# Pairing of PSUM products with vector work in the transformed 17-tap convolution, within the hand-ordered schedule of the two-layer GNN kernel

A Trainium2 kernel in Tile, reviewed for correctness before it was run.

## The reference

~~~python
import numpy as np
import jax
import jax.numpy as jnp
def _softmax(x, axis=-1):
    return jax.nn.softmax(x, axis=axis)
def _gelu(x):
    return jax.nn.gelu(x, approximate=True)
def _silu(x):
    return jax.nn.silu(x)
def _sigmoid(x):
    return jax.nn.sigmoid(x)
def _layernorm(x, axis=-1, eps=1e-5):
    m = jnp.mean(x, axis=axis, keepdims=True)
    v = jnp.var(x, axis=axis, keepdims=True)
    return (x - m) / jnp.sqrt(v + eps)
def _scatter_add(tgt, idx, src, axis=0):
    return tgt.at[idx].add(src)
def _segment_sum(src, seg, n):
    return jax.ops.segment_sum(src, seg, n)
kernel_name = 'mk_adj_resnorm_d2_adj_256_caf652'
def setup_inputs(seed: int = 0):
    np.random.seed(seed)
    _w = jnp.asarray
    def _rec_inputs():
        import jax
        import jax.numpy as jnp
        _gk = jax.random.key(seed)
        x = 7.22e-05 + 1 * jax.random.normal(jax.random.fold_in(_gk, 1), (64, 256, 256), jnp.float32)
        _a = jax.random.bernoulli(jax.random.fold_in(_gk, 2), 0.125, (64, 256, 256))
        _a = jnp.logical_or(_a, jnp.swapaxes(_a, -1, -2))
        _a = jnp.logical_or(_a, jnp.eye(256, dtype=bool))
        _af = _a.astype(jnp.float32)
        adj = _af
        return x, adj
    x, adj = _rec_inputs()
    def _L0_gnn_setup():
        import jax, jax.numpy as jnp
        import numpy as np
        from jax import lax
        DIM = 256
        EPS = 1e-05
        def _bn(h, g, b, m, v):
            scale = g / jnp.sqrt(v + EPS)
            return h * scale[None, :, None] + (b - m * scale)[None, :, None]
        def _conv1d(h, w, pad):
            return lax.conv_general_dilated(h, w, window_strides=(1,), padding=[(pad, pad)], dimension_numbers=('NCH', 'OIH', 'NCH'))
        key = jax.random.key(seed)
        ks = jax.random.split(key, 16)
        bs, n, d = (16, 2048, DIM)
        s = 0.05
        return {'x': jax.random.normal(ks[0], (bs, n, d), jnp.float32), 'mask': jnp.ones((bs, n, n), jnp.float32), 'w_se': jax.random.normal(ks[1], (3, d), jnp.float32) * s, 'b_se': jnp.zeros((3,), jnp.float32), 'conv1_w': jax.random.normal(ks[2], (d, d, 1), jnp.float32) * s, 'bn1_g': jnp.ones((d,), jnp.float32), 'bn1_b': jnp.zeros((d,), jnp.float32), 'bn1_m': jnp.zeros((d,), jnp.float32), 'bn1_v': jnp.ones((d,), jnp.float32), 'conv2_w': jax.random.normal(ks[3], (d, d, 17), jnp.float32) * s, 'bn2_g': jnp.ones((d,), jnp.float32), 'bn2_b': jnp.zeros((d,), jnp.float32), 'bn2_m': jnp.zeros((d,), jnp.float32), 'bn2_v': jnp.ones((d,), jnp.float32), 'w_msg': jax.random.normal(ks[4], (d, d), jnp.float32) * s, 'b_msg': jnp.zeros((d,), jnp.float32), 'w_ih': jax.random.normal(ks[5], (3 * d, 2 * d), jnp.float32) * s, 'b_ih': jnp.zeros((3 * d,), jnp.float32), 'w_hh': jax.random.normal(ks[6], (3 * d, d), jnp.float32) * s, 'b_hh': jnp.zeros((3 * d,), jnp.float32)}
    _L0_gnn_all = _L0_gnn_setup()
    _L0_gnn_in = {k: v for k, v in _L0_gnn_all.items() if k in ('w_se', 'b_se', 'conv1_w', 'bn1_g', 'bn1_b', 'bn1_m', 'bn1_v', 'conv2_w', 'bn2_g', 'bn2_b', 'bn2_m', 'bn2_v', 'w_msg', 'b_msg', 'w_ih', 'b_ih', 'w_hh', 'b_hh', )}
    del _L0_gnn_all
    def _L1_gnn_setup():
        import jax, jax.numpy as jnp
        import numpy as np
        B, K, H = (32, 1024, 256)
        LN_EPS = 1e-05
        def layer_norm(x, gamma, beta):
            mu = jnp.mean(x, axis=-1, keepdims=True)
            var = jnp.mean(jnp.square(x - mu), axis=-1, keepdims=True)
            return (x - mu) * jax.lax.rsqrt(var + LN_EPS) * gamma + beta
        key = jax.random.key(seed)
        k1, k2, k3, k4 = jax.random.split(key, 4)
        x = jax.random.normal(k1, (B, K, H), dtype=jnp.float32)
        adj = jax.random.uniform(k2, (B, K, K), dtype=jnp.float32)
        s = 1.0 / np.sqrt(H)
        W_rel = jax.random.normal(k3, (H, H), dtype=jnp.float32) * s
        b_rel = jnp.zeros((H,), dtype=jnp.float32)
        W_root = jax.random.normal(k4, (H, H), dtype=jnp.float32) * s
        ln_gamma = jnp.ones((H,), dtype=jnp.float32)
        ln_beta = jnp.zeros((H,), dtype=jnp.float32)
        return {'x': x, 'adj': adj, 'W_rel': W_rel, 'b_rel': b_rel, 'W_root': W_root, 'ln_gamma': ln_gamma, 'ln_beta': ln_beta}
    _L1_gnn_all = _L1_gnn_setup()
    _L1_gnn_in = {k: v for k, v in _L1_gnn_all.items() if k in ('W_rel', 'b_rel', 'W_root', 'ln_gamma', 'ln_beta', )}
    del _L1_gnn_all
    return {
        "x": x,
        "adj": adj,
        "L0_gnn_w_se": _L0_gnn_in["w_se"],
        "L0_gnn_b_se": _L0_gnn_in["b_se"],
        "L0_gnn_conv1_w": _L0_gnn_in["conv1_w"],
        "L0_gnn_bn1_g": _L0_gnn_in["bn1_g"],
        "L0_gnn_bn1_b": _L0_gnn_in["bn1_b"],
        "L0_gnn_bn1_m": _L0_gnn_in["bn1_m"],
        "L0_gnn_bn1_v": _L0_gnn_in["bn1_v"],
        "L0_gnn_conv2_w": _L0_gnn_in["conv2_w"],
        "L0_gnn_bn2_g": _L0_gnn_in["bn2_g"],
        "L0_gnn_bn2_b": _L0_gnn_in["bn2_b"],
        "L0_gnn_bn2_m": _L0_gnn_in["bn2_m"],
        "L0_gnn_bn2_v": _L0_gnn_in["bn2_v"],
        "L0_gnn_w_msg": _L0_gnn_in["w_msg"],
        "L0_gnn_b_msg": _L0_gnn_in["b_msg"],
        "L0_gnn_w_ih": _L0_gnn_in["w_ih"],
        "L0_gnn_b_ih": _L0_gnn_in["b_ih"],
        "L0_gnn_w_hh": _L0_gnn_in["w_hh"],
        "L0_gnn_b_hh": _L0_gnn_in["b_hh"],
        "L1_gnn_W_rel": _L1_gnn_in["W_rel"],
        "L1_gnn_b_rel": _L1_gnn_in["b_rel"],
        "L1_gnn_W_root": _L1_gnn_in["W_root"],
        "L1_gnn_ln_gamma": _L1_gnn_in["ln_gamma"],
        "L1_gnn_ln_beta": _L1_gnn_in["ln_beta"],
    }
def reference(x, adj, L0_gnn_w_se, L0_gnn_b_se, L0_gnn_conv1_w, L0_gnn_bn1_g, L0_gnn_bn1_b, L0_gnn_bn1_m, L0_gnn_bn1_v, L0_gnn_conv2_w, L0_gnn_bn2_g, L0_gnn_bn2_b, L0_gnn_bn2_m, L0_gnn_bn2_v, L0_gnn_w_msg, L0_gnn_b_msg, L0_gnn_w_ih, L0_gnn_b_ih, L0_gnn_w_hh, L0_gnn_b_hh, L1_gnn_W_rel, L1_gnn_b_rel, L1_gnn_W_root, L1_gnn_ln_gamma, L1_gnn_ln_beta):
    import jax
    import jax.numpy as jnp
    def _L0_gnn_ref(x, mask, w_se, b_se, conv1_w, bn1_g, bn1_b, bn1_m, bn1_v, conv2_w, bn2_g, bn2_b, bn2_m, bn2_v, w_msg, b_msg, w_ih, b_ih, w_hh, b_hh):
        import jax, jax.numpy as jnp
        import numpy as np
        from jax import lax
        DIM = 256
        EPS = 1e-05
        def _bn(h, g, b, m, v):
            scale = g / jnp.sqrt(v + EPS)
            return h * scale[None, :, None] + (b - m * scale)[None, :, None]
        def _conv1d(h, w, pad):
            return lax.conv_general_dilated(h, w, window_strides=(1,), padding=[(pad, pad)], dimension_numbers=('NCH', 'OIH', 'NCH'))
        d = x.shape[-1]
        xc = jnp.transpose(x, (0, 2, 1))
        h = _bn(_conv1d(xc, conv1_w, 0), bn1_g, bn1_b, bn1_m, bn1_v)
        h = jax.nn.relu(h)
        h = _bn(_conv1d(h, conv2_w, 8), bn2_g, bn2_b, bn2_m, bn2_v)
        x_conv = jnp.transpose(jax.nn.relu(h + xc), (0, 2, 1))
        s = x @ w_se.T + b_se
        sq = jnp.sum(s * s, axis=-1)
        dist = sq[:, :, None] + sq[:, None, :] - 2.0 * jnp.einsum('bnd,bmd->bnm', s, s)
        A = jnp.exp(-dist) * mask
        msg = jax.nn.relu(x @ w_msg.T + b_msg)
        x_nmp = jnp.einsum('bnm,bmd->bnd', A, msg)
        x_in = jnp.concatenate([x_conv, x_nmp], axis=-1)
        gi = x_in @ w_ih.T + b_ih
        gh = x @ w_hh.T + b_hh
        gi_r, gi_z, gi_n = (gi[..., :d], gi[..., d:2 * d], gi[..., 2 * d:])
        gh_r, gh_z, gh_n = (gh[..., :d], gh[..., d:2 * d], gh[..., 2 * d:])
        r = jax.nn.sigmoid(gi_r + gh_r)
        z = jax.nn.sigmoid(gi_z + gh_z)
        nn_ = jnp.tanh(gi_n + r * gh_n)
        return (1.0 - z) * nn_ + z * x
    def _L1_gnn_ref(x, adj, W_rel, b_rel, W_root, ln_gamma, ln_beta):
        import jax, jax.numpy as jnp
        import numpy as np
        B, K, H = (32, 1024, 256)
        LN_EPS = 1e-05
        def layer_norm(x, gamma, beta):
            mu = jnp.mean(x, axis=-1, keepdims=True)
            var = jnp.mean(jnp.square(x - mu), axis=-1, keepdims=True)
            return (x - mu) * jax.lax.rsqrt(var + LN_EPS) * gamma + beta
        h = layer_norm(x, ln_gamma, ln_beta)
        agg = jnp.einsum('bij,bjh->bih', adj, h)
        conv = jnp.einsum('bkh,ho->bko', agg, W_rel) + b_rel + jnp.einsum('bkh,ho->bko', h, W_root)
        return x + jax.nn.relu(conv)
    x = _layernorm(x + _L0_gnn_ref(x, adj, L0_gnn_w_se, L0_gnn_b_se, L0_gnn_conv1_w, L0_gnn_bn1_g, L0_gnn_bn1_b, L0_gnn_bn1_m, L0_gnn_bn1_v, L0_gnn_conv2_w, L0_gnn_bn2_g, L0_gnn_bn2_b, L0_gnn_bn2_m, L0_gnn_bn2_v, L0_gnn_w_msg, L0_gnn_b_msg, L0_gnn_w_ih, L0_gnn_b_ih, L0_gnn_w_hh, L0_gnn_b_hh), axis=-1)
    x = _layernorm(x + _L1_gnn_ref(x, adj, L1_gnn_W_rel, L1_gnn_b_rel, L1_gnn_W_root, L1_gnn_ln_gamma, L1_gnn_ln_beta), axis=-1)
    return x
~~~

## The kernel before

This version deadlocked:

~~~text
DeadlockException: Deadlock detected!
Tile adj_2191 (needed by I-2192, InstDMACopy from kernel.py::435) is waiting for a slot of tag 'adj' (without tag= or offset=, a tile's tag is its name) of pool 'work' (bufs=4); all of that tag's slots are held by adj_1338, adj_1516, adj_1751, adj_1970.
Tile ps_nmp_2126 (needed by I-2127, InstMatmult from kernel.py::487) is waiting for a slot of tag 'ps' of pool 'psum' (bufs=8); all of that tag's slots are held by ps_k1_2003, ps_k1_2106, ps_k2_2004, ps_k2_2107, ps_k3_2005, ps_k3_2108, ps_out_2066, ps_out_2070.
If the tiles on a line above must be live at the same time, raise bufs= for their tag or give some of them another tag.
  line 719, in kernel: with tile.TileContext(nc) as tc:
~~~

~~~python
import math
from contextlib import ExitStack
import numpy as np
import concourse.bass as bass
import concourse.tile as tile
from concourse import mybir
from concourse.masks import make_identity
from concourse._compat import with_exitstack
F32 = mybir.dt.float32
AF = mybir.ActivationFunctionType
ALU = mybir.AluOpType
P = 128
B, N, D = 64, 256, 256
C = D // P
TAPS, PAD = 17, 8
EPS = 1e-5
R_MSG, R_REL, R_GAMMA, R_BETA, R_IH, R_HH = 0, 256, 512, 768, 1024, 1792
R_ALL = 2560
M, T = 16, 32
BG = 8
NB = B // BG
PI = math.pi
def leaf_angles(phi, m):
    if m == 1:
        return [phi]
    return leaf_angles(phi / 2, m // 2) + leaf_angles(phi / 2 + PI, m // 2)
V, U, S, S2, SLOTS = 0, 16, 32, 40, 48
HP_LEN = 4 * C * BG * (M + 1)
PE_WEIGHT = 0.15
FRONT = 42.0
LEAVES = [(V + k, V + 8 + k, a) for k, a in enumerate(leaf_angles(PI / 2, 8))]
LEAVES += [(U + 8 + k, U + 12 + k, a) for k, a in enumerate(leaf_angles(PI / 2, 4))]
LEAVES += [(U + 4 + k, U + 6 + k, a) for k, a in enumerate(leaf_angles(PI / 2, 2))]
LEAVES += [(U + 2, U + 3, PI / 2)]
NM = 3 * len(LEAVES) + 3
def tap_matrix():
    k = np.arange(TAPS)
    cols = []
    for _, _, a in LEAVES:
        c, d = np.cos(k * a) / (T / 2), -np.sin(k * a) / (T / 2)
        cols += [c, d - c, c + d]
    cols += [np.ones(TAPS) / T, (-1.0) ** k / T, np.zeros(TAPS)]
    return np.stack(cols, 1).astype(np.float32)
def quarter(th):
    q = th >= PI / 2
    a = th - PI / 2 if q else th
    return math.tan(a), math.cos(a), q
@with_exitstack
def gnn_two_layers(
    ctx: ExitStack,
    tc: tile.TileContext,
    x: bass.AP,
    adjT: bass.AP,
    w1T: bass.AP,
    w2T: bass.AP,
    wseT: bass.AP,
    wmsgT: bass.AP,
    wihT: bass.AP,
    whhT: bass.AP,
    wrel: bass.AP,
    wroot: bass.AP,
    chan: bass.AP,
    rows: bass.AP,
    bse: bass.AP,
    out: bass.AP,
):
    nc = tc.nc
    const = ctx.enter_context(tc.tile_pool(name="const", bufs=1))
    work = ctx.enter_context(tc.tile_pool(name="work", bufs=2))
    psum = ctx.enter_context(tc.tile_pool(name="psum", bufs=8, space=bass.MemoryType.PSUM))
    def bank(name):
        return psum.tile([P, 512], F32, tag="ps", name=name)
    def stt(o, in0, s, in1, op0=ALU.mult, op1=ALU.add):
        nc.vector.scalar_tensor_tensor(o, in0, s, in1, op0=op0, op1=op1)
    ident = const.tile([P, P], F32)
    make_identity(nc, ident)
    mhalf = const.tile([P, 8], F32)
    nc.vector.memset(mhalf, -0.5)
    ones = const.tile([P, P], F32)
    nc.vector.memset(ones, 1.0)
    tm = tap_matrix()
    tb = np.zeros((2 * TAPS, 2 * NM), np.float32)
    tb[:TAPS, :NM] = tm
    tb[TAPS:, NM:] = tm
    tb_dram = nc.inline_tensor(tb, name="tap_matrix")
    ab = np.zeros((4, 2), np.float32)
    ab[:3, 0] = 1.0
    ab[3, 1] = 1.0
    ab_dram = nc.inline_tensor(ab, name="last_row_one")
    def x_by_tiles(b, q):
        t = work.tile([P, 4, D], F32, tag="xb", name="xb")
        nc.sync.dma_start(
            out=t, in_=x[b * BG:(b + 1) * BG].rearrange("g (t j) d -> (g t) j d", j=M)[:, 4 * q:4 * q + 4, :])
        return t
    def weight(src, k, n, name, eng, at=None):
        t = const.tile([P, k // P, n], F32, name=name) if at is None else at
        eng.dma_start(out=t, in_=src.rearrange("(c p) n -> p c n", p=P))
        return t
    w1 = weight(w1T, D, D, "w1", nc.scalar)
    chan_sb = const.tile([P, 8, C], F32)
    nc.scalar.dma_start(out=chan_sb, in_=chan)
    tap_sb = const.tile([2 * TAPS, 2 * NM], F32)
    nc.scalar.dma_start(out=tap_sb, in_=tb_dram.ap())
    lone = const.tile([4, 2], F32)
    nc.scalar.dma_start(out=lone, in_=ab_dram.ap())
    wms = const.tile([P, C, D + 4], F32)
    nc.vector.memset(wms[:, :, D + 3:], 0.0)
    nc.scalar.dma_start(out=wms[:, :, :D], in_=wmsgT.rearrange("(c p) n -> p c n", p=P))
    nc.scalar.dma_start(out=wms[:, :, D:D + 3], in_=wseT.rearrange("(c p) n -> p c n", p=P))
    bse_row = const.tile([P, 3], F32)
    nc.scalar.dma_start(out=bse_row, in_=bse.rearrange("r o -> o r").to_broadcast([P, 3]))
    bmsg = const.tile([P, D], F32)
    nc.scalar.dma_start(out=bmsg, in_=rows[:, R_MSG:R_MSG + D].to_broadcast([P, D]))
    brel = const.tile([P, D], F32)
    nc.scalar.dma_start(out=brel, in_=rows[:, R_REL:R_REL + D].to_broadcast([P, D]))
    brzn = const.tile([P, 4 * D], F32)
    nc.scalar.dma_start(out=brzn[:, :3 * D], in_=rows[:, R_IH:R_IH + 3 * D].to_broadcast([P, 3 * D]))
    nc.scalar.dma_start(out=brzn[:, 3 * D:], in_=rows[:, R_HH + 2 * D:R_HH + 3 * D].to_broadcast([P, D]))
    bhh = work.tile([P, 2 * D], F32, tag="rz", name="bhh")
    nc.scalar.dma_start(out=bhh, in_=rows[:, R_HH:R_HH + 2 * D].to_broadcast([P, 2 * D]))
    nc.vector.tensor_add(brzn[:, :2 * D], brzn[:, :2 * D], bhh)
    gb = const.tile([P, 2, C], F32)
    nc.scalar.dma_start(out=gb, in_=rows[:, R_GAMMA:R_GAMMA + 2 * D].rearrange("o (v c p) -> p (o v) c", p=P, c=C))
    bn_scale, bn_shift = [], []
    for i in range(2):
        g_, b_, m_, v_ = (chan_sb[:, 4 * i + j, :] for j in range(4))
        sc = const.tile([P, C], F32, name=f"bnsc{i}")
        sh = const.tile([P, C], F32, name=f"bnsh{i}")
        tmp = const.tile([P, C], F32, name=f"bntmp{i}")
        nc.gpsimd.tensor_scalar_add(tmp, v_, EPS)
        nc.gpsimd.tensor_tensor(sc, tmp, mhalf[:, :C], ALU.pow)
        nc.vector.tensor_mul(sc, sc, g_)
        nc.vector.tensor_mul(sh, m_, sc)
        nc.vector.tensor_sub(sh, b_, sh)
        bn_scale.append(sc)
        bn_shift.append(sh)
    bn2_row = const.tile([P, 2, D], F32)
    for i, v in enumerate((bn_scale[1], bn_shift[1])):
        ps = bank("ps_row")
        for c in range(C):
            dg = work.tile([P, P], F32, tag="dg", name="dg", bufs=1)
            nc.vector.tensor_scalar(dg, ident, v[:, c:c + 1], None, ALU.mult)
            nc.tensor.matmul(ps[:, c * P:(c + 1) * P], ones, dg, start=True, stop=True)
        nc.scalar.copy(bn2_row[:, i, :], ps[:, :D])
    w2m = tc.dram_tile([NM, C, P, D], F32, name="w2m")
    def filters():
        scale = bn2_row[:2 * NM, 0, :].unsqueeze(1).to_broadcast([2 * NM, 2, D])
        for c in range(C):
            for p0 in range(0, P // 2, 8):
                wt = work.tile([2 * TAPS, 8, D], F32, tag="xc", name="wt", bufs=3)
                for h in range(2):
                    q = p0 + h * P // 2
                    src = w2T[c, q:q + 8].rearrange("p k o -> k p o")
                    nc.sync.dma_start(out=wt[h * TAPS:h * TAPS + 16], in_=src[:16])
                    nc.sync.dma_start(out=wt[h * TAPS + 16:(h + 1) * TAPS], in_=src[16:])
                for k in range(0, 8, 4):
                    wo = work.tile([2 * NM, 4, D], F32, tag="rz", name="wo")
                    for j in range(0, 4, 2):
                        ps = bank("ps_w")
                        nc.tensor.matmul(ps[:2 * NM], tap_sb, wt[:, k + j:k + j + 2, :].rearrange("k p o -> k (p o)"),
                                         start=True, stop=True)
                        pv, wv = ps[:2 * NM].rearrange("f (p o) -> f p o", p=2), wo[:, j:j + 2, :]
                        if j == 0:
                            nc.vector.tensor_mul(wv, pv, scale)
                        else:
                            nc.scalar.copy(wv, pv)
                            nc.gpsimd.tensor_mul(wv, wv, scale)
                    for h in range(2):
                        q = p0 + h * P // 2 + k
                        nc.sync.dma_start(out=w2m[:, c, q:q + 4, :], in_=wo[h * NM:(h + 1) * NM])
                    yield
    XF = const.tile([P, S2 * D + 2 * HP_LEN], F32)
    X = XF[:, :SLOTS * D].rearrange("p (s e) -> p s e", e=D)
    HP = [XF[:, S2 * D + h * HP_LEN:S2 * D + (h + 1) * HP_LEN].rearrange("p (j c g k) -> p j c g k", j=4, c=C, g=BG)
          for h in range(2)]
    XC = {}
    def sl(a, n, step=1):
        return X[:, a:a + n] if step == 1 else X[:, a:a + (n - 1) * step + 1:step]
    def cost(n):
        return 0.15 + 0.265 * n
    def halves(base, n, size, second):
        v = X[:, base:base + n * size].rearrange("p (n s) e -> p n s e", s=size)
        return v[:, :, size // 2:, :] if second else v[:, :, :size // 2, :]
    def temps(a, n, size):
        return X[:, a:a + n * size].rearrange("p (n s) e -> p n s e", s=size)
    def split(re, im, size, phis, tmp):
        h, n = size // 2, len(phis)
        t_re, t_im = tmp, tmp + n * h
        cs = []
        for k, phi in enumerate(phis):
            tan, c, turned = quarter(phi / 2)
            cs.append(c)
            br, bi = sl(re + k * size + h, h), sl(im + k * size + h, h)
            tr, ti = sl(t_re + k * h, h), sl(t_im + k * h, h)
            if turned:
                stt(tr, br, -tan, bi, op1=ALU.subtract)
                yield cost(h)
                stt(ti, bi, -tan, br)
            else:
                stt(tr, bi, -tan, br)
                yield cost(h)
                stt(ti, br, tan, bi)
            yield cost(h)
        k = 0
        while k < n:
            m = k
            while m < n and abs(cs[m] - cs[k]) < 1e-12:
                m += 1
            for base, t in ((re, t_re), (im, t_im)):
                a = halves(base + k * size, m - k, size, False)
                b = halves(base + k * size, m - k, size, True)
                tt = temps(t + k * h, m - k, h)
                stt(b, tt, -cs[k], a)
                yield cost((m - k) * h)
                stt(a, tt, cs[k], a)
                yield cost((m - k) * h)
            k = m
    def merge(re, im, size, phis, scales, tmp, new):
        h, n = size // 2, len(phis)
        t_re, t_im = tmp, tmp + n * h
        same = all(abs(x0 - x1) < 1e-12 for s0, s1 in scales for x0, x1 in zip(s0, s1))
        for base, t in ((re, t_re), (im, t_im)):
            a, b = halves(base, n, size, False), halves(base, n, size, True)
            tt = temps(t, n, h)
            if same:
                nc.vector.tensor_sub(tt, a, b)
                yield cost(n * h)
                nc.vector.tensor_add(a, a, b)
                yield cost(n * h)
                continue
            assert n == 1 and h % 2 == 0
            for j in range(2):
                rho = scales[0][1][j] / scales[0][0][j]
                a2, b2 = sl(base + j, h // 2, 2), sl(base + h + j, h // 2, 2)
                stt(sl(t + j, h // 2, 2), b2, -rho, a2)
                yield cost(h // 2)
                stt(a2, b2, rho, a2)
                yield cost(h // 2)
        for k, phi in enumerate(phis):
            tan, c, turned = quarter(phi / 2)
            hr, hi = sl(re + k * size + h, h), sl(im + k * size + h, h)
            dr, di = sl(t_re + k * h, h), sl(t_im + k * h, h)
            if turned:
                stt(hr, dr, -tan, di)
                yield cost(h)
                stt(hi, di, -tan, dr, op1=ALU.subtract)
            else:
                stt(hr, di, tan, dr)
                yield cost(h)
                stt(hi, dr, -tan, di)
            yield cost(h)
            new.append(scales[k][0] + [c * s for s in scales[k][0]])
    def tree(phi, size):
        levels = [[phi]]
        while size > 2:
            levels.append([a for p_ in levels[-1] for a in (p_ / 2, p_ / 2 + PI)])
            size //= 2
        return levels
    TREES = [(V, V + 8, 8), (U + 8, U + 12, 4), (U + 4, U + 6, 2)]
    def split_all(re, im, size, tmp):
        for phis in tree(PI / 2, size):
            yield from split(re, im, size, phis, tmp)
            size //= 2
    def merge_all(re, im, size, tmp, result):
        levels = tree(PI / 2, size)
        scales = [[1.0] for _ in range(size)]
        s = 2
        for phis in reversed(levels):
            new = []
            yield from merge(re, im, s, phis, [(scales[2 * k], scales[2 * k + 1]) for k in range(len(phis))], tmp, new)
            scales = new
            s *= 2
        result.append(scales[0])
    def butterflies(pairs):
        for o, a, b, n, add in pairs:
            (nc.vector.tensor_add if add else nc.vector.tensor_sub)(sl(o, n), sl(a, n), sl(b, n))
            yield cost(n)
    def split_u():
        yield from butterflies([
            (S2, U, U + 8, 8, True), (U + 8, U, U + 8, 8, False),
            (U, S2, S2 + 4, 4, True), (U + 4, S2, S2 + 4, 4, False),
            (S2, U, U + 2, 2, True), (U + 2, U, U + 2, 2, False),
            (U, S2, S2 + 1, 1, True), (U + 1, S2, S2 + 1, 1, False)])
        for re, im, size in TREES[:0:-1]:
            yield from split_all(re, im, size, S2)
        yield from butterflies([(S2, U + 8, U + 12, 4, True), (S2 + 4, U + 4, U + 6, 2, True),
                                (S2 + 6, U + 2, U + 3, 1, True)])
    def load_w(first, n):
        t = work.tile([P, 3, C, D], F32, tag="w2", name="w2")
        nc.sync.dma_start(out=t[:, :n], in_=w2m[first:first + n].rearrange("f c p o -> p f c o"))
        return t
    def product(ps, slot, w, m):
        for c in range(C):
            nc.tensor.matmul(ps, X[:, slot, c * P:(c + 1) * P], w[:, m, c, :], start=(c == 0), stop=(c == C - 1))
    def products(first, sums):
        p1, p2, p3 = bank("ps_k1"), bank("ps_k2"), bank("ps_k3")
        re, im, _ = LEAVES[first]
        for k in range(2):
            w = load_w(3 * (first + k), 3)
            at = slice(k * D, (k + 1) * D)
            product(p1[:, at], sums + k, w, 0)
            product(p2[:, at], re + k, w, 1)
            product(p3[:, at], im + k, w, 2)
        def take():
            k1 = sl(sums, 2).rearrange("p s e -> p (s e)")
            nc.scalar.copy(k1, p1)
            nc.vector.tensor_sub(sl(re, 2).rearrange("p s e -> p (s e)"), k1, p3)
            nc.vector.tensor_add(sl(im, 2).rearrange("p s e -> p (s e)"), k1, p2)
        return take
    def last_products():
        w = load_w(3 * 14, 3)
        wr = load_w(3 * 15, 2)
        p1, p2, p3 = bank("ps_k1"), bank("ps_k2"), bank("ps_k3")
        product(p1[:, :D], S2 + 6, w, 0)
        product(p1[:, D:], U + 2, w, 1)
        product(p2[:, :D], U + 3, w, 2)
        product(p3[:, :D], U, wr, 0)
        product(p3[:, D:], U + 1, wr, 1)
        def take():
            nc.scalar.copy(X[:, S2 + 6, :], p1[:, :D])
            nc.scalar.copy(X[:, U + 1, :], p3[:, D:])
            nc.vector.tensor_sub(X[:, U + 2, :], X[:, S2 + 6, :], p2[:, :D])
            nc.vector.tensor_add(X[:, U + 3, :], X[:, S2 + 6, :], p1[:, D:])
            nc.vector.tensor_add(X[:, U, :], p3[:, :D], bn2_row[:, 1, :])
        return take
    def beside(makes, vector, total):
        spent, take = 0.0, None
        for i, make in enumerate(makes):
            new = make()
            yield PE_WEIGHT * 5.2
            if take:
                take()
                yield 2 * cost(2)
            take = new
            while spent < total * (i + 1) / len(makes):
                t = next(vector, None)
                if t is None:
                    break
                spent += t
                yield t
        for t in vector:
            yield t
        take()
        yield 2 * cost(2)
    def conv(b):
        for h in range(2):
            e = 0 if h == 0 else M
            nc.gpsimd.memset(HP[h][:, :, :, :, e:e + 1], 0.0)
        for q in (0, 2, 1, 3):
            xb = x_by_tiles(b, q)
            xTc = work.tile([P, C, 512], F32, tag="xTc", name="xTc", bufs=1)
            for c in range(C):
                ps = bank("ps_xTc")
                for j in range(4):
                    nc.tensor.transpose(ps[:, j * P:(j + 1) * P], xb[:, j, c * P:(c + 1) * P], ident)
                nc.scalar.copy(xTc[:, c, :], ps)
            yield PE_WEIGHT
            hp = HP[0] if q >= 2 else HP[1]
            at = 1 if q >= 2 else 0
            for o in range(C):
                ps = bank("ps_c1")
                for c in range(C):
                    nc.tensor.matmul(ps, w1[:, c, o * P:(o + 1) * P], xTc[:, c, :], start=(c == 0), stop=(c == C - 1))
                nc.scalar.activation(hp[:, :, o, :, at:at + M], ps.rearrange("p (j g t) -> p j g t", j=4, g=BG),
                                     AF.Relu, bias=bn_shift[0][:, o:o + 1], scale=bn_scale[0][:, o:o + 1])
                yield PE_WEIGHT * 1.7
            def fold(r0, hp):
                hv = hp.rearrange("p j c g k -> p (j c g) k")
                for first, op in ((V + r0, ALU.subtract), (U + r0, ALU.add)):
                    nc.vector.tensor_tensor(sl(first, 4).rearrange("p s (r t) -> p (s r) t", t=M),
                                            hv[:, :, 0:M], hv[:, :, 1:M + 1], op)
                    yield cost(4)
            yield from fold((4 * q + PAD) % M, hp)
        yield from split_all(*TREES[0], S)
        yield from butterflies([(S, V, V + 8, 8, True)])
        yield from beside([lambda k=k: products(k, S + k) for k in range(0, 8, 2)], split_u(), 22.0)
        scales = []
        yield from beside([lambda k=k: products(k, S2 + k - 8) for k in range(8, 14, 2)] + [last_products],
                          merge_all(*TREES[0], S, scales), 28.0)
        yield from merge_all(*TREES[1], S2, scales)
        yield from merge_all(*TREES[2], S2, scales)
        sv, s8, s4 = scales
        yield from butterflies([(S2, U, U + 1, 1, True), (S2 + 1, U, U + 1, 1, False),
                                (U, S2, U + 2, 2, True), (U + 2, S2, U + 2, 2, False)])
        for j in range(2):
            stt(sl(S2 + j, 2, 2), sl(U + 4 + j, 2, 2), s4[j], sl(U + j, 2, 2))
            yield cost(2)
            stt(sl(S2 + 4 + j, 2, 2), sl(U + 4 + j, 2, 2), -s4[j], sl(U + j, 2, 2))
            yield cost(2)
        for j in range(4):
            stt(sl(U + j, 2, 4), sl(U + 8 + j, 2, 4), s8[j], sl(S2 + j, 2, 4))
            yield cost(2)
            stt(sl(U + 8 + j, 2, 4), sl(U + 8 + j, 2, 4), -s8[j], sl(S2 + j, 2, 4))
            yield cost(2)
        for j in range(8):
            stt(sl(V + j, 2, 8), sl(V + j, 2, 8), sv[j], sl(U + j, 2, 8))
            yield cost(2)
        xcs = [work.tile([P, C, 4, N], F32, tag="xc", name="xc", bufs=3) for _ in range(2)]
        def channels(q):
            for o in range(C):
                ps = bank("ps_xc")
                for j in range(4):
                    nc.tensor.transpose(ps[:, j * P:(j + 1) * P], X[:, V + 4 * q + j, o * P:(o + 1) * P], ident)
                pv = ps.rearrange("p (j g t) -> p j g t", j=4, g=BG)
                for h in range(2):
                    nc.scalar.activation(
                        xcs[h][:, o].rearrange("p g (t j) -> p j g t", j=M)[:, 4 * q:4 * q + 4],
                        pv[:, :, 4 * h:4 * h + 4, :], AF.Relu)
                yield 1.0
        before = None
        for q in range(4):
            xb = x_by_tiles(b, q)
            nc.vector.tensor_add(sl(V + 4 * q, 4), sl(V + 4 * q, 4), xb)
            yield cost(4)
            if before:
                yield from before
            before = channels(q)
        yield from before
        for g in range(BG):
            XC[b * BG + g] = (xcs[g // 4], g % 4)
    wih = weight(wihT, 2 * D, 3 * D, "wih", nc.scalar)
    whh = weight(whhT, D, 3 * D, "whh", nc.scalar)
    wrr = const.tile([P, C, 2 * D], F32)
    nc.scalar.dma_start(out=wrr[:, :, :D], in_=wrel.rearrange("(c p) n -> p c n", p=P))
    nc.scalar.dma_start(out=wrr[:, :, D:], in_=wroot.rearrange("(c p) n -> p c n", p=P))
    nc.gpsimd.tensor_scalar(wrr, wrr, 0.5, None, ALU.mult)
    nc.gpsimd.tensor_scalar(brel, brel, 0.5, None, ALU.mult)
    XG, ADJ, XT, NMP, AT, MSG, X1, H, ST, RZ, OUTS = ({} for _ in range(11))
    def load(k):
        if k >= B:
            return
        XG[k] = work.tile([P, C, D], F32, tag="x", name="x", bufs=3)
        nc.sync.dma_start(out=XG[k], in_=x[k].rearrange("(c p) d -> p c d", p=P))
        ADJ[k] = work.tile([P, C, N], F32, tag="adj", name="adj", bufs=4)
        nc.sync.dma_start(out=ADJ[k], in_=adjT[k].rearrange("(c p) n -> p c n", p=P))
    def transposes(k):
        XT[k] = work.tile([P, C, N], F32, tag="xT", name="xT", bufs=3)
        ps = bank("ps_xT")
        for c in range(C):
            for n in range(C):
                q = c * N + n * P
                nc.tensor.transpose(ps[:, q:q + P], XG[k][:, n, c * P:(c + 1) * P], ident)
        nc.scalar.copy(XT[k].rearrange("p c n -> p (c n)"), ps)
    def messages(k):
        MSG[k] = work.tile([P, C, D], F32, tag="msg", name="msg")
        st = work.tile([P, C, 4], F32, tag="st", name="st", bufs=3)
        for m in range(C):
            ps = bank("ps_msg")
            for c in range(C):
                nc.tensor.matmul(ps[:, :D + 4], XT[k][:, c, m * P:(m + 1) * P], wms[:, c, :],
                                 start=(c == 0), stop=(c == C - 1))
            nc.vector.tensor_add(st[:, m, 0:3], ps[:, D:D + 3], bse_row)
            nc.vector.tensor_add(MSG[k][:, m, :], ps[:, :D], bmsg)
        nc.scalar.activation(MSG[k], MSG[k], AF.Relu)
        sq = work.tile([P, C, 3], F32, tag="sq", name="sq")
        ns = work.tile([P, C], F32, tag="ns", name="ns", bufs=3)
        nc.gpsimd.tensor_mul(sq, st[:, :, 0:3], st[:, :, 0:3])
        nc.gpsimd.tensor_add(ns, sq[:, :, 0], sq[:, :, 1])
        nc.gpsimd.tensor_add(ns, ns, sq[:, :, 2])
        nc.gpsimd.tensor_scalar(st[:, :, 3], ns, -0.5, None, ALU.mult)
        nc.gpsimd.tensor_scalar(ns, ns, -1.0, None, ALU.mult)
        ST[k] = (st, ns)
    def factors(k):
        st, ns = ST[k]
        ps = bank("ps_sT")
        for m in range(C):
            nc.tensor.transpose(ps[:4, m * P:(m + 1) * P], st[:, m, :], ident)
        lr = work.tile([4, 2, N], F32, tag="lr", name="lr", bufs=1)
        nc.scalar.activation(lr[:, 0, :], ps[:4, :N], AF.Identity, bias=lone[:, 1:2], scale=lone[:, 0:1])
        nc.vector.tensor_copy(lr[:, 1, :], ps[:4, :N])
        ST[k] = (lr, ns)
    def distances(k):
        lr, ns = ST[k]
        AT[k] = work.tile([P, C, N], F32, tag="AT", name="AT")
        ps = bank("ps_dist")
        for m in range(C):
            nc.tensor.matmul(ps[:, m * N:(m + 1) * N], lr[:, 0, m * P:(m + 1) * P], lr[:, 1, :], start=True, stop=True)
        for m in range(C):
            nc.scalar.activation(AT[k][:, m, :], ps[:, m * N:(m + 1) * N], AF.Exp, bias=ns[:, m:m + 1], scale=2.0)
    def mask(k):
        nc.vector.tensor_mul(AT[k], AT[k], ADJ[k])
    def passing(k):
        NMP[k] = work.tile([P, C, N], F32, tag="nmp", name="nmp")
        ps = bank("ps_nmp")
        for d in range(C):
            for m in range(C):
                nc.tensor.matmul(ps[:, d * N:(d + 1) * N], MSG[k][:, m, d * P:(d + 1) * P], AT[k][:, m, :],
                                 start=(m == 0), stop=(m == C - 1))
        nc.scalar.copy(NMP[k].rearrange("p c n -> p (c n)"), ps)
    def inputs(k, n):
        xc, g = XC[k]
        q = slice(n * P, (n + 1) * P)
        return q, [NMP[k][:, 0, q], NMP[k][:, 1, q], xc[:, 0, g, q], xc[:, 1, g, q]], (2, 3, 0, 1)
    def gates_rz(k, n):
        if n == 0:
            RZ[k] = (work.tile([P, C, 2 * D], F32, tag="rz", name="rz"),
                     work.tile([P, C, 2 * D], F32, tag="gn", name="gn"))
        q, ins, order = inputs(k, n)
        prz = bank("ps_rz")
        for c in range(C):
            nc.tensor.matmul(prz, XT[k][:, c, q], whh[:, c, 0:2 * D], start=(c == 0), stop=False)
        for i, t in zip(order, ins):
            nc.tensor.matmul(prz, t, wih[:, i, 0:2 * D], start=False, stop=(i == 1))
        rz = RZ[k][0]
        nc.vector.tensor_add(rz[:, n, :], prz, brzn[:, :2 * D])
        nc.scalar.activation(rz[:, n, :], rz[:, n, :], AF.Tanh, scale=0.5)
    def gates_n(k, n):
        q, ins, order = inputs(k, n)
        pn = bank("ps_n")
        for c in range(C):
            nc.tensor.matmul(pn[:, D:], XT[k][:, c, q], whh[:, c, 2 * D:], start=(c == 0), stop=(c == C - 1))
        for j, (i, t) in enumerate(zip(order, ins)):
            nc.tensor.matmul(pn[:, :D], t, wih[:, i, 2 * D:], start=(j == 0), stop=(j == 3))
        nc.vector.tensor_add(RZ[k][1][:, n, :], pn, brzn[:, 2 * D:])
    def stats(mv, k, src):
        st = work.tile([P, 6], F32, tag="bst", name="bst", bufs=4)
        nc.vector.bn_stats(st, src)
        nc.vector.bn_aggr(mv[:, k, :], st)
    def update(k):
        rz, gn = RZ[k]
        nn = work.tile([P, C, D], F32, tag="nn", name="nn", bufs=1)
        stt(nn, rz[:, :, :D], 1.0, gn[:, :, D:], op0=ALU.add, op1=ALU.mult)
        stt(nn, nn, 0.5, gn[:, :, :D])
        nc.scalar.activation(nn, nn, AF.Tanh)
        yield
        w = work.tile([P, C, D], F32, tag="w", name="w", bufs=1)
        nc.vector.tensor_sub(w, XG[k], nn)
        stt(w, rz[:, :, D:], 3.0, w, op0=ALU.add, op1=ALU.mult)
        stt(w, nn, 4.0, w)
        mv = work.tile([P, C, 2], F32, tag="mv", name="mv", bufs=4)
        for n in range(C):
            stats(mv, n, w[:, n, :])
        q = work.tile([P, 2, C], F32, tag="q", name="q", bufs=4)
        nc.gpsimd.tensor_scalar(q[:, 0, :], mv[:, :, 1], 4 * EPS, None, ALU.add)
        nc.gpsimd.tensor_scalar(q[:, 1, :], mv[:, :, 1], 1 + EPS, 4 * EPS * EPS, ALU.mult, ALU.add)
        nc.gpsimd.tensor_tensor(q, q, mhalf[:, :2 * C].rearrange("p (a c) -> p a c", a=2), ALU.pow)
        sh = work.tile([P, C], F32, tag="sh", name="sh", bufs=4)
        nc.gpsimd.tensor_mul(sh, mv[:, :, 0], q[:, 0, :])
        nc.gpsimd.tensor_scalar(sh, sh, -1.0, None, ALU.mult)
        yield
        H[k] = work.tile([P, C, D], F32, tag="h", name="h", bufs=1)
        X1[k] = work.tile([P, C, D], F32, tag="x1", name="x1", bufs=2)
        for n in range(C):
            nc.vector.tensor_scalar(H[k][:, n, :], w[:, n, :], mv[:, n, 0:1], q[:, 1, n:n + 1],
                                    ALU.subtract, ALU.mult)
        for n in range(C):
            nc.scalar.activation(X1[k][:, n, :], w[:, n, :], AF.Identity, bias=sh[:, n:n + 1], scale=q[:, 0, n:n + 1])
        yield
    def transposes_h(k):
        hT = work.tile([P, C, N], F32, tag="hT", name="hT", bufs=1)
        ps = bank("ps_hT")
        for c in range(C):
            for n in range(C):
                q = c * N + n * P
                nc.tensor.transpose(ps[:, q:q + P], H[k][:, n, c * P:(c + 1) * P], ident)
        for c in range(C):
            nc.scalar.activation(hT[:, c, :], ps[:, c * N:(c + 1) * N], AF.Identity,
                                 bias=gb[:, 1, c:c + 1], scale=gb[:, 0, c:c + 1])
        H[k] = hT
    def project(k):
        hT = H[k]
        hr = work.tile([P, C, D], F32, tag="hr", name="hr", bufs=1)
        outs = []
        for n in range(C):
            ps = bank("ps_out")
            for c in range(C):
                nc.tensor.matmul(ps, hT[:, c, n * P:(n + 1) * P], wrr[:, c, :], start=(c == 0), stop=(c == C - 1))
            nc.scalar.copy(hr[:, n, :], ps[:, :D])
            outs.append(ps)
        OUTS[k] = (hr, outs)
    def aggregate(k):
        hr, outs = OUTS[k]
        y = work.tile([P, C, D], F32, tag="y", name="y")
        for n in range(C):
            po = outs[n][:, D:]
            for m in range(C):
                nc.tensor.matmul(po, ADJ[k][:, m, n * P:(n + 1) * P], hr[:, m, :], start=False, stop=(m == C - 1),
                                 skip_group_check=True)
            nc.vector.tensor_add(y[:, n, :], po, brel)
        yield
        stt(y, y, 0.0, X1[k], op0=ALU.max, op1=ALU.add)
        mv = work.tile([P, C, 2], F32, tag="mv", name="mv3", bufs=4)
        for n in range(C):
            stats(mv, n, y[:, n, :])
        q = work.tile([P, C], F32, tag="q3", name="q3", bufs=4)
        sh = work.tile([P, C], F32, tag="sh", name="sh3", bufs=4)
        nc.gpsimd.tensor_scalar(q, mv[:, :, 1], EPS / 4, None, ALU.add)
        nc.gpsimd.tensor_tensor(q, q, mhalf[:, :C], ALU.pow)
        nc.gpsimd.tensor_mul(sh, mv[:, :, 0], q)
        nc.gpsimd.tensor_scalar(sh, sh, -1.0, None, ALU.mult)
        yield
        for n in range(C):
            nc.scalar.activation(y[:, n, :], y[:, n, :], AF.Identity, bias=sh[:, n:n + 1], scale=q[:, n:n + 1])
        nc.scalar.dma_start(out=out[k].rearrange("(c p) d -> p c d", p=P), in_=y)
        yield
    def step(g):
        if g is not None:
            next(g, None)
    with tc.manual_schedule(engines={mybir.EngineType.PE, mybir.EngineType.DVE, mybir.EngineType.Activation,
                             mybir.EngineType.Pool, mybir.EngineType.SP}):
        first, total = conv(0), 0.0
        fl = filters()
        for i in range(32):
            next(fl)
            while total < FRONT * (i + 1) / 32:
                total += next(first)
        for _ in fl:
            pass
        load(0)
        load(1)
        early = [lambda: transposes(0), lambda: messages(0), lambda: transposes(1), lambda: messages(1),
                 lambda: factors(0), lambda: distances(0), lambda: mask(0), lambda: passing(0)]
        mark = total
        for t in first:
            total += t
            if early and total > mark + 6.0:
                mark = total
                early.pop(0)()
        for f in early:
            f()
        POINTS = 10
        y_left = None
        for b in range(NB):
            coming = conv(b + 1) if b + 1 < NB else iter(())
            done, at, goal = 0.0, 0, BG * POINTS - 4
            def pump():
                nonlocal done, at
                at += 1
                while done < total * at / goal:
                    t = next(coming, None)
                    if t is None:
                        done = 1e9
                    else:
                        done += t
            for k in range(b * BG, (b + 1) * BG):
                load(k + 2)
                up = update(k)
                agg = None
                gates_rz(k, 0)
                pump()
                if k + 1 < B:
                    factors(k + 1)
                gates_n(k, 0)
                pump()
                step(y_left)
                if k > 0:
                    transposes_h(k - 1)
                if k + 1 < B:
                    distances(k + 1)
                pump()
                gates_rz(k, 1)
                if k + 1 < B:
                    mask(k + 1)
                pump()
                gates_n(k, 1)
                pump()
                if k > 0:
                    project(k - 1)
                step(up)
                pump()
                if k + 2 < B:
                    transposes(k + 2)
                step(up)
                pump()
                if k + 1 < B:
                    passing(k + 1)
                pump()
                if k > 0:
                    agg = aggregate(k - 1)
                step(agg)
                step(up)
                pump()
                if k + 2 < B:
                    messages(k + 2)
                step(agg)
                pump()
                y_left = agg
            for _ in coming:
                pass
        step(y_left)
        transposes_h(B - 1)
        project(B - 1)
        agg = aggregate(B - 1)
        for _ in range(3):
            step(agg)
def kernel(x, adj, L0_gnn_w_se, L0_gnn_b_se, L0_gnn_conv1_w, L0_gnn_bn1_g, L0_gnn_bn1_b, L0_gnn_bn1_m,
           L0_gnn_bn1_v, L0_gnn_conv2_w, L0_gnn_bn2_g, L0_gnn_bn2_b, L0_gnn_bn2_m, L0_gnn_bn2_v,
           L0_gnn_w_msg, L0_gnn_b_msg, L0_gnn_w_ih, L0_gnn_b_ih, L0_gnn_w_hh, L0_gnn_b_hh,
           L1_gnn_W_rel, L1_gnn_b_rel, L1_gnn_W_root, L1_gnn_ln_gamma, L1_gnn_ln_beta):
    import concourse.bacc as bacc
    from concourse.bass_utils import run_bass_kernel_spmd
    a = np.asarray
    laid_out = {
        "x": a(x),
        "adjT": a(adj).transpose(0, 2, 1),
        "w1T": a(L0_gnn_conv1_w)[:, :, 0].T,
        "w2T": a(L0_gnn_conv2_w).transpose(1, 2, 0).reshape(C, P, TAPS, D),
        "wseT": a(L0_gnn_w_se).T,
        "wmsgT": a(L0_gnn_w_msg).T,
        "wihT": a(L0_gnn_w_ih).T,
        "whhT": a(L0_gnn_w_hh).T,
        "wrel": a(L1_gnn_W_rel),
        "wroot": a(L1_gnn_W_root),
        "chan": np.stack([a(v).reshape(C, P) for v in (
            L0_gnn_bn1_g, L0_gnn_bn1_b, L0_gnn_bn1_m, L0_gnn_bn1_v,
            L0_gnn_bn2_g, L0_gnn_bn2_b, L0_gnn_bn2_m, L0_gnn_bn2_v)]).transpose(2, 0, 1),
        "rows": np.concatenate([a(v) for v in (
            L0_gnn_b_msg, L1_gnn_b_rel, L1_gnn_ln_gamma, L1_gnn_ln_beta,
            L0_gnn_b_ih, L0_gnn_b_hh)]).reshape(1, R_ALL),
        "bse": a(L0_gnn_b_se).reshape(3, 1),
    }
    nc = bacc.Bacc("TRN2", target_bir_lowering=False, num_devices=1)
    arrays, args = {}, []
    for name, v in laid_out.items():
        v = np.ascontiguousarray(v)
        arrays[f"in_{name}_dram"] = v
        args.append(nc.dram_tensor(f"in_{name}_dram", v.shape, mybir.dt.from_np(v.dtype), kind="ExternalInput").ap())
    args.append(nc.dram_tensor("out_0_dram", (B, N, D), F32, kind="ExternalOutput").ap())
    with tile.TileContext(nc) as tc:
        gnn_two_layers(tc, *args)
    r = run_bass_kernel_spmd(nc, [arrays], core_ids=[0])
    return r.results[0]["out_0_dram"]
~~~

## The change

The change reshapes `beside`, which issues the transform-domain matmuls of the convolution next to a stream of vector work. Each trio of PSUM banks is now filled, covered by its share of vector steps and evacuated within the same trip, instead of being held until the next trio has been issued. That halves the banks the convolution holds across yields, so the per-graph steps can always get a bank from the eight-slot pool. Whatever vector work is left over runs after the last evacuation.

~~~diff
--- before.py
+++ after.py
@@ -323,26 +323,21 @@
             nc.vector.tensor_add(X[:, U + 3, :], X[:, S2 + 6, :], p1[:, D:])
             nc.vector.tensor_add(X[:, U, :], p3[:, :D], bn2_row[:, 1, :])
         return take
     def beside(makes, vector, total):
-        spent, take = 0.0, None
+        spent = 0.0
         for i, make in enumerate(makes):
-            new = make()
+            take = make()
             yield PE_WEIGHT * 5.2
-            if take:
-                take()
-                yield 2 * cost(2)
-            take = new
             while spent < total * (i + 1) / len(makes):
                 t = next(vector, None)
                 if t is None:
                     break
                 spent += t
                 yield t
-        for t in vector:
-            yield t
-        take()
-        yield 2 * cost(2)
+            take()
+            yield 2 * cost(2)
+        yield from vector
     def conv(b):
         for h in range(2):
             e = 0 if h == 0 else M
             nc.gpsimd.memset(HP[h][:, :, :, :, e:e + 1], 0.0)
~~~

## The check

The check is the build for the chip, then a run in the instruction-level simulator with its race detector on. The run must end, and the outputs must be finite and agree with the reference within bounds. The ways it can end:

A. it passes
B. a data race: two accesses to the same memory (SBUF, PSUM or DRAM) that nothing orders, a PSUM bank conflict among them
C. a semaphore race: a wait that different increments can meet, or an increment or clear that is not ordered with a wait and can change what the wait sees
D. deadlock or hang: instructions wait on each other for ever, whether the build finds the cycle, the simulator stops, or the run times out
E. NaN or inf turns up in an output or on the way
F. wrong values: finite, but they differ from the reference by more than the check allows
G. a read of memory that was never written or still holds another tile's data, or an access out of bounds
H. the build refuses the kernel: no space, an operand or instruction that the hardware rules do not allow, or a check of the builder such as low-precision accumulation
I. the chip stops the program with an error

## The review, before the run

**PSUM slots.** `products` and `last_products` take three banks each. The new loop calls `take()` before the next `make()`, so the convolution holds at most 3 banks across a yield, where it held 6 before. `project` holds two `ps_out` banks until the first step of `aggregate`. `transposes` and `passing` each add one short-lived bank. The peak is 3 + 2 + 1 = 6 of 8, so the reported cycle is broken. The `adj` wait was SP running ahead: `load(k + 2)` needs ADJ k-1 to k+2, which is four of four, and `aggregate(k - 1)` frees the oldest.

**Order inside `beside`.**
- The first call pairs leaves in V and sums in S with `split_u`, which touches U and S2 only.
- The second pairs sums in S2 and leaves in U with `merge_all(*TREES[0], S, scales)`, which touches V and S only.
- Moving `take()` ahead of the leftover vector work therefore changes no value.
- `yield from vector` still drains the generator, so `scales` is appended before it is unpacked.

**Other tags, checked safe.**
- `w2`: two tiles per make, consumed at once, bufs=2.
- `xc`: one old tile and two new ones, bufs=3. The old first tile is finished by the fourth graph of the batch.
- `x`, `xT`, `msg`, `nmp`, `AT`, `x1`, `y`, `h`, `hT`, `hr`, `lr`: live counts stay within bufs in program order.
- SBUF: about 86 KB const and 120 KB work, below the roughly 208 KiB usable.

**PSUM accumulation, safe.** The two halves of `p1` share a bank, but each group finishes before the next start. The Trainium skill's "PSUM — Partial Sum Buffer" says a starting matmul clears the bank's bits and not its data. `aggregate` adds into columns whose bits `project` set.

**DRAM tile `w2m`: the place that deserves the least trust.** `filters()` writes it in 2·8·2 = 32 chunks, one per yield. `load_w` reads `w2m[first:first + n]` over every c and p. Only program order makes those reads follow the writes. The front loop interleaves the two generators with `while total < FRONT * (i + 1) / 32`, and FRONT is 42.

The cost of `conv(0)` before its first product:
- Four q trips: 4·(0.15 + 2·0.255 + 2·1.21) = 12.32.
- `split_all` on V: 7.26 + 7.56 + 8.76 = 23.58.
- The butterfly into S: 2.27.
- Sum: 38.17.

At i = 28 the threshold is 38.06, so the butterfly is issued and total reaches 38.17. At i = 29 the threshold is 39.375, so the next `next(first)` enters `beside` and calls `products(0, S)`. Only 30 of the 32 filter chunks have been issued then. The missing ones are c = 1 with p0 = 56, which are rows 56–63 and 120–127.

The two `load_w` DMAs of that first product therefore read 16 rows per filter that nothing has written. The tracker sees no earlier writer for those rows. It makes the two later chunk writes wait for the read, so this is neither a race nor a deadlock. To be safe with FRONT at 42, the first product would have to come at i = 31 or later, with a total of at least 40.69 before it.

The cost model agrees with the deadlock message. The whole conv costs 140.86, and the second `products` of the second `beside` falls at 77.245. That lies between pump thresholds 41 and 42 (75.99 and 77.84). This is the second pump after a `load`, where `ps_k1_2003` sits after `adj_1970`.

The simulator fills unwritten memory with NaN. `product` contracts over those partitions, so every column of the first `ps_k1`, `ps_k2` and `ps_k3` becomes NaN. `take()` stores this in S, V and V+8, and the merges spread it through V to graphs 0–7. Later batches read a complete `w2m`. The edit does not touch this ordering; the earlier build simply stopped before running.

**Numerics.** The eps scaling (4·EPS, EPS/4), tanh-as-sigmoid gates and halved `wrr` and `brel` are consistent with the reference.

Chances: A 10%, B 2%, C 1%, D 4%, E 62%, F 5%, G 13%, H 2%, I 1%.

Forecast: E

## The result

The version produced NaN or inf.

~~~text
NonfiniteError: w2m_134 has 12288 nan elements, 6.25%
~~~

## The repair

A later version passed the same check. Against the failing version:

~~~diff
--- before.py
+++ after.py
@@ -27,7 +27,7 @@
 V, U, S, S2, SLOTS = 0, 16, 32, 40, 48
 HP_LEN = 4 * C * BG * (M + 1)
 PE_WEIGHT = 0.15
-FRONT = 42.0
+FRONT = 36.0
 LEAVES = [(V + k, V + 8 + k, a) for k, a in enumerate(leaf_angles(PI / 2, 8))]
 LEAVES += [(U + 8 + k, U + 12 + k, a) for k, a in enumerate(leaf_angles(PI / 2, 4))]
 LEAVES += [(U + 4 + k, U + 6 + k, a) for k, a in enumerate(leaf_angles(PI / 2, 2))]
~~~

## Why

**The fault.** The scratch tensor `w2m` is read by `conv(0)` before `filters()` has written all of it. Nothing in the code states that order. It comes only from the interleaving in the front loop, which a cost estimate drives: `next(fl)` issues one filter chunk, then `while total < FRONT * (i + 1) / 32:` advances `first = conv(0)`.

`filters()` yields 2·8·2 = 32 times. Each chunk writes `w2m[:, c, q:q + 4, :]` for `h` in 0 and 1, so 8 rows of one `c`. `load_w` reads `w2m[first:first + n]` over all `c` and `p`, so it needs all 32 chunks.

**When the first read comes.** The yields of `conv(0)` before its first `products` sum as follows:
- Four `q` trips of 0.15 + 2·0.255 + 2·1.21 give 12.32.
- `split_all(*TREES[0], S)` gives 7.26 + 7.56 + 8.76 = 23.58.
- The butterfly into `S` gives 2.27.

The total is 38.17. With `FRONT = 42.0`, the total before the butterfly is 35.90 and the threshold at i = 27 is 36.75, so the butterfly is issued there. The threshold at i = 28, 38.0625, is already passed. At i = 29 the 30th chunk is issued and the threshold is 39.375. Since 38.17 is below it, the next `next(first)` enters `beside` and calls `products(0, S)`, which issues two `load_w(..., 3)`.

Chunks 31 and 32 do not exist yet in program order. They are `c = 1`, `p0 = 56`, `k = 0` and `k = 4`. The dependency tracking has no earlier write to wait for.

The yields after that are 0.78 for the product and 2.27 for the first step of `split_u`. They bring the total to 41.22, past the i = 30 threshold of 40.6875. So only this first product reads too early.

**The message.** One `load_w(..., 3)` reads 3·2·128·256 = 196,608 elements. The two missing chunks are 16 rows of 256 in each of three filters, which is 12,288 elements, or 6.25%. Both figures match "w2m_134 has 12288 nan elements, 6.25%". With 31 chunks written the figure would have been 3.125%. NaN is the simulator's fill for unwritten memory, so the check stopped at the read of `w2m` itself, before any matmul used the data.

**The edit under review.** The change to `beside` did not create this. The first `make()` is called at the same total in the old and the new form, and the front loop is unchanged. The earlier version failed with a deadlock that the build reported, so its reads of `w2m` were never simulated.

**The repair.** Its only line is `FRONT = 36.0`. The largest threshold is now 36, at i = 31, and 38.17 is never below it. In `conv(0)`, `products(0, S)` can therefore be entered only from `for t in first:`, which stands after `for _ in fl:` has drained the filters. Every write of `w2m` then precedes every read in program order, so the reads receive real data. This cures the run; it does not merely silence the check.

The cure remains a tuned constant. By the same arithmetic, reads start too early once `FRONT * 31 / 32` exceeds 38.17, that is, above about 39.4. A change in `cost`, in `PE_WEIGHT` or in the steps before the first product would move that limit. A structural form would finish `filters()` before the first `products` whatever the estimates say; not run.

**Not settled.** The message does not say which of the two early `load_w` calls was caught, since both have the same counts. How far the NaN would have spread is not shown either.

## On a chip

By the code, harm could follow on a chip as well: the first product's two loads would fetch whatever DRAM held in those 16 rows per filter, and the convolution of the first eight graphs would be computed from it. The values would be stale or arbitrary rather than reliably NaN. This rests on the code alone, with no chip run shown.

## The review in hindsight

The review was right in its forecast and in the cause. The deciding step was to treat `w2m` as ordered "Only" by program order, and then to add up the yields of `conv(0)` against `FRONT * (i + 1) / 32` instead of assuming that the filters finish first. Its 38.17 against 39.375 at i = 29, and "Only 30 of the 32 filter chunks have been issued then", give the 6.25% of the message exactly. Its named rows, 56–63 and 120–127 of `c = 1`, fit that count.

It also saw that the edit left this ordering untouched and that the earlier build had stopped before running. Two small differences remain. It placed the butterfly at i = 28, where the totals put it at i = 27 (35.90 against 36.75); this changes nothing at i = 29. And it followed the NaN into `ps_k1`, `ps_k2` and `ps_k3`, while the tool reported it earlier, at `w2m` itself.

## What to carry to other kernels

When two generators are interleaved by an estimated cost, and one fills a DRAM scratch tensor that the other reads whole, add up the costs to the first read and count the writes issued by then. Dependency tracking orders a read only after writes that come earlier in program order; a write issued later cannot supply it. After a deadlock that the build reports is removed, also check code the edit did not touch, because the build that deadlocked never simulated any of it.
